# Two 76-node sub-windows per chunk for the near segment sums, f32 one-hots built directly, and accumulator clearing moved to ScalarE

A Trainium2 kernel in raw Bass, reviewed for correctness before it was run.

## The reference

~~~python
import numpy as np
import jax
import jax.numpy as jnp
def _softmax(x, axis=-1):
    return jax.nn.softmax(x, axis=axis)
def _gelu(x):
    return jax.nn.gelu(x, approximate=True)
def _silu(x):
    return jax.nn.silu(x)
def _sigmoid(x):
    return jax.nn.sigmoid(x)
def _layernorm(x, axis=-1, eps=1e-05):
    m = jnp.mean(x, axis=axis, keepdims=True)
    v = jnp.var(x, axis=axis, keepdims=True)
    return (x - m) / jnp.sqrt(v + eps)
def _scatter_add(tgt, idx, src, axis=0):
    return tgt.at[idx].add(src)
def _segment_sum(src, seg, n):
    return jax.ops.segment_sum(src, seg, n)
kernel_name = 'mk_gnn_resnorm_d2_gnn_r8_540b69'
def setup_inputs(seed: int=0):
    np.random.seed(seed)
    _w = jnp.asarray
    def _rec_inputs():
        import jax
        import jax.numpy as jnp
        _gk = jax.random.key(seed)
        x = -0.0001079 + 1 * jax.random.normal(jax.random.fold_in(_gk, 1), (12500, 32), jnp.float32)
        _s = jax.random.randint(jax.random.fold_in(_gk, 2), (100000,), 0, 12500, jnp.int32)
        _d = jax.random.randint(jax.random.fold_in(_gk, 3), (100000,), 0, 12500, jnp.int32)
        _loop = jnp.arange(12500, dtype=jnp.int32)
        src = jnp.concatenate([_s, _d, _loop])
        dst = jnp.concatenate([_d, _s, _loop])
        _o = jnp.argsort(dst, stable=True)
        src = src[_o]
        dst = dst[_o]
        edge_attr_32 = 0.000216709 + 1.00012 * jax.random.normal(jax.random.fold_in(_gk, 11), (212500, 32), jnp.float32)
        edge_attr_4 = 0.000714719 + 1.00021 * jax.random.normal(jax.random.fold_in(_gk, 12), (212500, 4), jnp.float32)
        return (x, src, dst, edge_attr_32, edge_attr_4)
    x, src, dst, edge_attr_32, edge_attr_4 = _rec_inputs()
    def _L0_gnn_setup():
        import jax, jax.numpy as jnp
        import numpy as np
        NUM_NODES = 12500
        EMB_DIM = 32
        NUM_EDGES = 200000
        key = jax.random.key(seed)
        k1, k2 = jax.random.split(key)
        edge_index = jax.random.randint(k1, (2, NUM_EDGES), 0, NUM_NODES, dtype=jnp.int64)
        embedding_weight = jax.random.normal(k2, (NUM_NODES, EMB_DIM), dtype=jnp.float32)
        return {'edge_index': edge_index, 'embedding_weight': embedding_weight}
    _L0_gnn_all = _L0_gnn_setup()
    _L0_gnn_in = {k: v for k, v in _L0_gnn_all.items() if k in ()}
    del _L0_gnn_all
    def _L1_gnn_setup():
        import jax, jax.numpy as jnp
        import numpy as np
        MUL = 8
        N_NODES = 12500
        N_EDGES = 100000
        EDGE_DIM = 32
        MLP_DIM = 64
        W_NUMEL = 4 * MUL * MUL
        ALPHA = 0.25
        C110 = 1.0 / np.sqrt(3.0)
        SI_SCALE = 1.0 / np.sqrt(MUL)
        key = jax.random.key(seed)
        ks = jax.random.split(key, 10)
        node_attr = jax.random.normal(ks[0], (N_NODES, 4 * MUL), dtype=jnp.float32)
        edge_index = jax.random.randint(ks[1], (2, N_EDGES), 0, N_NODES, dtype=jnp.int64)
        edge_sh = jax.random.normal(ks[2], (N_EDGES, 4), dtype=jnp.float32)
        edge_feat = jax.random.normal(ks[3], (N_EDGES, EDGE_DIM), dtype=jnp.float32)
        W1 = jax.random.normal(ks[4], (EDGE_DIM, MLP_DIM), dtype=jnp.float32) / np.sqrt(EDGE_DIM)
        b1 = jnp.zeros((MLP_DIM,), dtype=jnp.float32)
        W2 = jax.random.normal(ks[5], (MLP_DIM, W_NUMEL), dtype=jnp.float32) / np.sqrt(MLP_DIM)
        b2 = jnp.zeros((W_NUMEL,), dtype=jnp.float32)
        si_w0 = jax.random.normal(ks[6], (MUL, MUL), dtype=jnp.float32)
        si_w1 = jax.random.normal(ks[7], (MUL, MUL), dtype=jnp.float32)
        return {'node_attr': node_attr, 'edge_index': edge_index, 'edge_sh': edge_sh, 'edge_feat': edge_feat, 'W1': W1, 'b1': b1, 'W2': W2, 'b2': b2, 'si_w0': si_w0, 'si_w1': si_w1}
    _L1_gnn_all = _L1_gnn_setup()
    _L1_gnn_in = {k: v for k, v in _L1_gnn_all.items() if k in ('W1', 'b1', 'W2', 'b2', 'si_w0', 'si_w1')}
    del _L1_gnn_all
    return {'x': x, 'src': src, 'dst': dst, 'edge_attr_32': edge_attr_32, 'edge_attr_4': edge_attr_4, 'L1_gnn_W1': _L1_gnn_in['W1'], 'L1_gnn_b1': _L1_gnn_in['b1'], 'L1_gnn_W2': _L1_gnn_in['W2'], 'L1_gnn_b2': _L1_gnn_in['b2'], 'L1_gnn_si_w0': _L1_gnn_in['si_w0'], 'L1_gnn_si_w1': _L1_gnn_in['si_w1']}
def reference(x, src, dst, edge_attr_32, edge_attr_4, L1_gnn_W1, L1_gnn_b1, L1_gnn_W2, L1_gnn_b2, L1_gnn_si_w0, L1_gnn_si_w1):
    import jax
    import jax.numpy as jnp
    def _L0_gnn_ref(edge_index, embedding_weight):
        import jax, jax.numpy as jnp
        import numpy as np
        NUM_NODES = 12500
        EMB_DIM = 32
        NUM_EDGES = 200000
        row, col = (edge_index[0], edge_index[1])
        n = embedding_weight.shape[0]
        ones = jnp.ones(row.shape[0], dtype=embedding_weight.dtype)
        deg = jax.ops.segment_sum(ones, col, num_segments=n)
        deg_inv_sqrt = jnp.where(deg > 0, jax.lax.rsqrt(jnp.maximum(deg, 1.0)), 0.0)
        norm = deg_inv_sqrt[row] * deg_inv_sqrt[col]
        msgs = embedding_weight[row] * norm[:, None]
        out = jax.ops.segment_sum(msgs, col, num_segments=n)
        return out
    def _L1_gnn_ref(node_attr, edge_index, edge_sh, edge_feat, W1, b1, W2, b2, si_w0, si_w1):
        import jax, jax.numpy as jnp
        import numpy as np
        MUL = 8
        N_NODES = 12500
        N_EDGES = 100000
        EDGE_DIM = 32
        MLP_DIM = 64
        W_NUMEL = 4 * MUL * MUL
        ALPHA = 0.25
        C110 = 1.0 / np.sqrt(3.0)
        SI_SCALE = 1.0 / np.sqrt(MUL)
        n = node_attr.shape[0]
        e = edge_sh.shape[0]
        h = jax.nn.relu(edge_feat @ W1 + b1)
        w = (h @ W2 + b2).reshape(e, 4, MUL, MUL)
        w_000, w_011, w_101, w_110 = (w[:, 0], w[:, 1], w[:, 2], w[:, 3])
        s = node_attr[:, :MUL]
        v = node_attr[:, MUL:].reshape(n, MUL, 3)
        src, dst = (edge_index[0], edge_index[1])
        s_e = s[src]
        v_e = v[src]
        sh0 = edge_sh[:, 0]
        sh1 = edge_sh[:, 1:4]
        m0 = ALPHA * (jnp.einsum('ei,eio->eo', s_e * sh0[:, None], w_000) + C110 * jnp.einsum('eim,em,eio->eo', v_e, sh1, w_110))
        m1 = ALPHA * (jnp.einsum('ei,em,eio->eom', s_e, sh1, w_011) + jnp.einsum('eim,eio->eom', v_e * sh0[:, None, None], w_101))
        out0 = jax.ops.segment_sum(m0, dst, num_segments=n)
        out1 = jax.ops.segment_sum(m1.reshape(e, MUL * 3), dst, num_segments=n).reshape(n, MUL, 3)
        out0 = out0 + SI_SCALE * (s @ si_w0)
        out1 = out1 + SI_SCALE * jnp.einsum('nim,io->nom', v, si_w1)
        return jnp.concatenate([out0, out1.reshape(n, MUL * 3)], axis=-1)
    edge_index = jnp.stack([src, dst])
    x = _layernorm(x + _L0_gnn_ref(edge_index, x), axis=-1)
    x = _layernorm(x + _L1_gnn_ref(x, edge_index, edge_attr_4, edge_attr_32, L1_gnn_W1, L1_gnn_b1, L1_gnn_W2, L1_gnn_b2, L1_gnn_si_w0, L1_gnn_si_w1), axis=-1)
    return x
_drawn_inputs = setup_inputs
def setup_inputs(seed=0):
    import zlib
    import numpy as np
    out = dict(_drawn_inputs(seed))
    spreads = {'L1_gnn_b1': (0.0, 0.1), 'L1_gnn_b2': (0.0, 0.1)}
    factors = {}
    for name, (base, spread) in spreads.items():
        noise = np.random.default_rng([zlib.crc32(name.encode()), seed]).standard_normal(out[name].shape)
        drawn = base * np.exp(spread * noise) if base else spread * noise
        out[name] = jnp.asarray(drawn.astype(out[name].dtype))
    for name, factor in factors.items():
        out[name] = (out[name] * factor).astype(out[name].dtype)
    return out
~~~

## The kernel before

This version passed the check below.

Parts that the change does not touch are left out, as marked.

~~~python
from contextlib import ExitStack
import concourse.bass as bass
from concourse import mybir
F32 = mybir.dt.float32
BF16 = mybir.dt.bfloat16
I32 = mybir.dt.int32
ALU = mybir.AluOpType
ACT = mybir.ActivationFunctionType
AX_X = mybir.AxisListType.X
RMAX = bass.bass_isa.ReduceOp.max
P = 128
TPG = 4
GPC = 4
TPC = TPG * GPC
LW = 144
D3 = 96
TWIN = 16
WIDE = 512
D = 32
MUL = 8
HID = 64
WN = 4 * MUL * MUL
M0 = MUL
M1 = 9 * MUL
DM = M1 - M0
ALPHA = 0.25
C110 = 1.0 / 3.0 ** 0.5
SI_SCALE = 1.0 / MUL ** 0.5
EPS = 1e-5
def gnn_program(nc, x_d, src_d, dst_d, first_d, efT_d, sh_d, w1_d, b1_d, w2_d, si_d, out_d):
    n_out = out_d.shape[0]
    NPAD = x_d.shape[0]
    NP = NPAD // P
    CHUNKS = src_d.shape[0]
    TILES = CHUNKS * TPC
    GROUPS = CHUNKS * GPC
    WIDES = -(-(n_out + LW) // WIDE)
    SUMW = WIDES * WIDE
    NC = P
    PIECES = 8
    CPP = NC // PIECES
    PW = CPP * D
    BPP = PW // P
    PAIRS = CHUNKS // 2
    SPLITS = 4
    SC = NC // SPLITS
    assert CHUNKS % 2 == 0 and CHUNKS >= 8 and n_out + LW <= SUMW and PW == 512 and NC * D3 <= 2 * SUMW
    ctx = ExitStack()
    with ctx:
        def sb(name, shape, dt=F32):
            return ctx.enter_context(nc.sbuf_tensor(name, shape, dt))
        def sem(name):
            return ctx.enter_context(nc.semaphore(name))
        y_d = nc.dram_tensor("scaled_x_table", (NPAD, D3), BF16).ap()
        x1_d = nc.dram_tensor("x1_table", (NPAD, D), F32).ap()
# ... lines 56 to 70 left out
        rel_b = sb("rel_b", [P, TILES], BF16)
        part_i = sb("part_i", [P, TILES], I32)
        rel_tile = part_i[:].bitcast(F32)
        first_tile_i = sumT_all[:, 0:TILES].bitcast(I32)
        hi, lo = (sumT_all[:, (6 + v) * TILES // 2:(7 + v) * TILES // 2].bitcast(BF16) for v in range(2))
        first_i = sb("first_i", [P, GROUPS], I32)
        first_f = sb("first_f", [P, CHUNKS])
        prod_all = sb("prod_all", [P, 2, TPG, 6, MUL, MUL])
        prod = [prod_all[:, b] for b in range(2)]
        lane = sb("lane", [P, LW, TPC], BF16)
        tile_i = prod_all[0:CHUNKS, 1].rearrange("p t c i o -> p (t c i o)")[:, 0:TPC].bitcast(I32)
        node_i = prod_all[0:CHUNKS, 1].rearrange("p t c i o -> p (t c i o)")[:, 256:512].bitcast(I32)
        node_f = prod_all[0:CHUNKS, 1].rearrange("p t c i o -> p (t c i o)")[:, 1152:1408]
        part2_i = prod_all[0:CHUNKS, 1].rearrange("p t c i o -> p (t c i o)")[:, 512:768].bitcast(I32)
        hi2 = prod_all[0:CHUNKS, 1].rearrange("p t c i o -> p (t c i o)")[:, 768:896].bitcast(BF16)
        lo2 = prod_all[0:CHUNKS, 1].rearrange("p t c i o -> p (t c i o)")[:, 896:1024].bitcast(BF16)
# ... lines 87 to 104 left out
        idx = [sb(f"idx{k}", [P, TPC], I32) for k in range(2)]
        yg = [sb(f"yg{k}", [P, TPC, D3], BF16) for k in range(2)]
        xg = [yg[k][:].rearrange("p t f -> p (t f)").bitcast(F32)[:, 0:TPC * D].rearrange("p (t f) -> p t f", f=D)
              for k in range(2)]
        sh = [sb(f"sh{k}", [P, TPC, 4]) for k in range(2)]
        efT = [sb(f"efT{k}", [P, TPG * P]) for k in range(2)]
        oh = [sb(f"oh{k}", [P, LW, TPC], BF16) for k in range(2)]
        ohf = sb("ohf", [P, TPC, LW])
        feat = [sb(f"feat{k}", [P, TPC, 3, MUL]) for k in range(2)]
        vec = [sb(f"vec{k}", [P, TPC, 3, MUL]) for k in range(2)]
        dots = sb("dots", [P, TPC, MUL, 3])
        hT = [sb(f"hT{b}", [P, TPG * P]) for b in range(2)]
        msg = [sb(f"msg{k}", [P, TPC, M1]) for k in range(2)]
        wide_lane = sb("wide_lane", [P, WIDE])
# ... lines 119 to 122 left out
        ohlo = q_sb[:, 0:64, :].rearrange("p c f -> p (c f)").bitcast(BF16)
        oht = z_sb[:, 64:128, :].rearrange("p c f -> p (c f)").bitcast(BF16).rearrange(
            "p (b t w) -> p b t w", b=4, w=TWIN)
        ps = ctx.enter_context(nc.psum_tensor("ps", [P, 8, 512], F32))
        ps_w = [ps[:, 2 * b:2 * b + 2, :].rearrange("p a (t n) -> p (a t) n", t=2) for b in range(2)]
        ps_h = [ps[:, 4 + b, :] for b in range(2)]
        ps_sum = [ps[0:m, 6:8, 0:LW] for m in (D3, DM)]
        ps_wide = [ps[0:m, 7, :] for m in (D3, DM)]
        ps_deg = ps[0:NP, 7, 0:NC]
        ps_count = ps[0:CHUNKS, 6, 0:TPC * TWIN]
        s_in = sem("s_in")
        s_xin = sem("s_xin")
        s_win = sem("s_win")
# ... lines 136 to 147 left out
        s_degree = sem("s_degree")
        s_root = sem("s_root")
        s_w2x = sem("s_w2x")
        s_table = [sem("s_y_table"), sem("s_x1_table")]
        s_idx = [[sem(f"s_idx{l}_{k}") for k in range(2)] for l in range(2)]
        s_begun = [sem(f"s_begun{l}") for l in range(2)]
        s_warm = sem("s_warm")
        s_ohf = sem("s_ohf")
        s_split = [sem("s_split_vector"), sem("s_split_scalar")]
        s_edge = [sem(f"s_edge{k}") for k in range(2)]
        s_g = [[sem(f"s_g{l}_{k}") for k in range(2)] for l in range(2)]
        s_oh = [sem(f"s_oh{l}") for l in range(2)]
        s_sum = [sem(f"s_sum{l}") for l in range(2)]
        s_acc = [sem(f"s_acc{l}") for l in range(2)]
# ... lines 162 to 191 left out
        def _(sp):
            sp.dma_start(dst_i[:], dst_d).then_inc(s_in, 16)
            sp.dma_start(first_tile_i, dst_d[0:1, :].to_broadcast([P, TILES])).then_inc(s_in, 16)
            sp.dma_start(first_i[:], first_d.to_broadcast([P, GROUPS])).then_inc(s_in, 16)
            sp.dma_start(tile_i, dst_d[0:1, :].rearrange("o (n t) -> (o n) t", t=TPC)).then_inc(s_in, 16)
# ... lines 197 to 253 left out
        def _(pool):
            pool.iota(lane_i[:], [[1, WIDE]], base=0, channel_multiplier=0).then_inc(s_pool_c, 1)
            pool.memset(ident[:], 0.0).then_inc(s_pool_c, 1)
            pool.wait_ge(s_pool_c, 2)
            pool.affine_select(out=ident[:], in_=ident[:], compare_op=ALU.not_equal, fill=1.0, base=0,
                               pattern=[[-1, P]], channel_multiplier=1).then_inc(s_pool_c, 1)
            pool.memset(zero_b[:], 0.0).then_inc(s_pool_c, 1)
            pool.memset(ones_at[:], 0.0).then_inc(s_pool_c, 1)
            pool.wait_ge(s_pool_c, 5)
            pool.memset(ones_at[:, CHUNKS:CHUNKS + 1], 1.0).then_inc(s_pool_c, 1)
            pool.memset(parts[:], 0.0).then_inc(s_pool_c, 1)
            for j in range(3):
                pool.wait_ge(s_pool_c, 7 + j)
                pool.affine_select(out=parts[:], in_=parts[:], compare_op=ALU.not_equal, fill=1.0, base=-D * j,
                                   pattern=[[-1, D]], channel_multiplier=1).then_inc(s_pool_c, 1)
            pool.memset(places[:], 0.0).then_inc(s_pool_c, 1)
            def place(made, cols, base, pattern):
                pool.wait_ge(s_pool_c, made)
                pool.affine_select(out=places[:, cols], in_=places[:, cols], compare_op=ALU.not_equal, fill=1.0, base=base,
                                   pattern=pattern, channel_multiplier=1).then_inc(s_pool_c, 1)
            place(11, slice(0, MUL), 0, [[-1, MUL]])
            place(12, slice(0, MUL), -MUL, [[-1, MUL]])
            place(13, slice(MUL, D), -2 * MUL, [[-1, MUL], [-MUL, 3]])
            place(14, slice(MUL, D), -5 * MUL, [[-1, MUL], [-MUL, 3]])
            pool.wait_ge(s_pool_c, 15)
            for b in range(2):
                pool.memset(hT[b][HID:P, :], 0.0).then_inc(s_hT1, 1)
                pool.wait_ge(s_hT1, 2 * b + 1)
                pool.memset(hT[b][HID:HID + 1, :], 1.0).then_inc(s_hT1, 1)
                pool.wait_ge(s_hT1, 2 * b + 2)
            pool.wait_ge(s_offsets, 4)
            pool.partition_all_reduce(spans[:], span[:], P, RMAX).then_inc(s_span, 1)
            pool.wait_ge(s_idx[0][0], 16)
            pool.indirect_dma_start(xg[0][:, 0, :], None, x_d,
                                    bass.IndirectOffsetOnAxis(ap=idx[0][:, 0:1], axis=0)).then_inc(s_warm, 16)
            pool.wait_ge(s_warm, 16)
            def gather(layer, k, i, rows, table):
                pool.wait_ge(s_idx[layer][k], 16 * i + 16)
                if not isinstance(i, int):
                    if layer == 0:
                        pool.wait_ge(s_sum[0], 2 * i + k - 1)
                    else:
                        pool.wait_ge(s_ft, 2 * (2 * i + k - 1))
                        pool.wait_ge(s_scal, 2 * (2 * i + k - 1))
                elif layer == 0:
                    pool.wait_ge(s_table[0], 16 * SPLITS)
                else:
                    pool.wait_ge(s_sum[0], CHUNKS)
                    pool.wait_ge(s_table[1], 16 * PIECES)
                pool.sem_inc(s_begun[layer], 1)
                for t in range(TPC):
# ... lines 305 to 315 left out
        def _(act):
            act.wait_ge(s_maxdeg, 1)
            act.activation(root[0:NP, :], root[0:NP, :], ACT.Sqrt).then_inc(s_root, 1)
            for q in range(SPLITS):
                c = slice(q * SC, (q + 1) * SC)
                for part in range(2):
                    act.wait_ge(s_split[0], 3 * q + part + 1)
                    act.activation(y3[0:NP, c, D * part:D * (part + 1)], z_sb[0:NP, c, :],
                                   ACT.Copy).then_inc(s_split[1], 1)
            def squares_and_deviations(layer):
                for q in range(PIECES):
                    act.wait_ge(s_cen[layer], q + 1)
                    act.activation(node_cols(q_sb, q), node_cols(z_sb, q), ACT.Square).then_inc(s_sq[layer], 1)
                act.wait_ge(s_var[layer], PIECES)
                act.activation(var[0:NP, :], var[0:NP, :], ACT.Sqrt, bias=eps[0:NP, :],
                               scale=1.0 / D).then_inc(s_std[layer], 1)
            squares_and_deviations(0)
            for q in range(PIECES):
                act.wait_ge(s_xt, q + 1)
                act.activation(x1T[:, q % 2, :, 0:NP],
                               ps_h[0].rearrange("p (b n) -> p b n", b=BPP)[:, :, 0:NP], ACT.Copy).then_inc(s_xtc, 1)
                act.wait_ge(s_si, q + 1)
                act.activation(node_cols(x_sb, q), ps_h[1][0:NP, :].rearrange("p (c f) -> p c f", f=D),
                               ACT.Copy).then_inc(s_sic, 1)
            def rectify(g):
                b = g % 2
                act.wait_ge(s_h, g + 1)
                if g == 0:
                    act.wait_ge(s_win, 64)
                    act.wait_ge(s_hT1, 4)
                if g >= 2:
                    act.wait_ge(s_w, g - 1)
                act.activation(hT[b][0:HID, :], ps_h[b][0:HID, :], ACT.Relu, bias=b1[:]).then_inc(s_relu, 1)
            def scalars(n):
                k = n % 2
                act.wait_ge(s_g[1][k], 16 * TPC * (n // 2 + 1))
                if n >= 2:
                    act.wait_ge(s_prod, 2 * GPC * (n - 1))
                act.activation(feat[k][:, :, 0::2, :], xg[k][:, :, 0:MUL].unsqueeze(2).to_broadcast([P, TPC, 2, MUL]),
                               ACT.Copy).then_inc(s_scal, 1)
                act.activation(vec[k][:].rearrange("p t m i -> p t i m"),
                               xg[k][:, :, MUL:D].rearrange("p t (i m) -> p t i m", m=3), ACT.Copy).then_inc(s_scal, 1)
            def one_hots_f32(n):
                act.wait_ge(s_oh[1], n + 1)
                if n >= 1:
                    act.wait_ge(s_sum[1], n)
                act.activation(ohf[:].rearrange("p t w -> p w t"), oh[n % 2][:], ACT.Copy).then_inc(s_ohf, 1)
            act.wait_ge(s_near, 1)
            all_near = act.value_load(near[0:1, 0:1], min_val=0, max_val=1)
            def rectified(near_sums):
                for n in range(CHUNKS):
                    rectify(GPC * n)
                    scalars(n)
                    rectify(GPC * n + 1)
                    rectify(GPC * n + 2)
                    rectify(GPC * n + 3)
                    if near_sums:
                        one_hots_f32(n)
            with act.If(all_near == 1):
                rectified(True)
            with act.Else():
                rectified(False)
            squares_and_deviations(1)
        @block.tensor
        def _(pe):
            ohhi_v = ohhi[:, 0:NP * TPC].rearrange("p (c t) -> p c t", t=TPC)
            ohlo_v = ohlo[:, 0:NC * TPC].rearrange("p (c t) -> p c t", t=TPC)
            ohhi_w = ohhi[:, 2048:2048 + NP * TPC].rearrange("p (c t) -> p c t", t=TPC)
            ohlo_w = ohlo[:, 2048:2048 + NC * TPC].rearrange("p (c t) -> p c t", t=TPC)
            pe.wait_ge(s_pool_c, 15)
            pe.wait_ge(s_near, 1)
            all_near = pe.value_load(near[0:1, 0:1], min_val=0, max_val=1)
            pe.matmul(ps_deg, zero_b[:, 0:NP], zero_b[:, 0:NC], start=True, stop=False)
            with pe.If(all_near == 1):
                for n in range(CHUNKS):
# ... lines 391 to 395 left out
                    if n % 4 == 3:
                        mm.then_inc(s_tmm, 1)
                for i in range(TWIN):
                    a, b = ((ohhi_v, ohlo_v), (ohhi_w, ohlo_w))[i % 2]
                    pe.wait_ge(s_ndoh, 3 * i + 10)
                    for t in range(TPC):
                        mm = pe.matmul(ps_deg, a[0:CHUNKS, :, t], b[0:CHUNKS, :, t], start=False, stop=False)
                    mm.then_inc(s_ndmm, 1)
            with pe.Else():
                with pe.Fori(0, PAIRS) as i:
                    for k, (a, b) in enumerate(((ohhi_v, ohlo_v), (ohhi_w, ohlo_w))):
                        pe.wait_ge(s_doh, 4 * i + 2 * k + 6)
                        for t in range(TPC):
                            mm = pe.matmul(ps_deg, a[:, :, t], b[:, :, t], start=False, stop=False)
                        mm.then_inc(s_dmm, 1)
            pe.matmul(ps_deg, zero_b[:, 0:NP], zero_b[:, 0:NC], start=False, stop=True).then_inc(s_degree, 1)
            def window_sums(layer, rows, n):
                k = n % 2
                if layer == 0:
                    pe.wait_ge(s_g[0][k], 16 * TPC * (n // 2 + 1))
                    pe.wait_ge(s_oh[0], n + 1)
                else:
                    pe.wait_ge(s_msg, 2 * n + 2)
                    pe.wait_ge(s_ohf, n + 1)
                if n >= 2:
                    pe.wait_ge(s_acc[layer], n - 1)
                for t in range(TPC):
                    mm = pe.matmul(ps_sum[layer][:, k, :], rows[:, t, :], oh[k][:, :, t] if layer == 0 else ohf[:, t, :],
                                   start=(t == 0), stop=(t == TPC - 1))
                mm.then_inc(s_sum[layer], 1)
            def wide_sums(layer, rows, n, landed):
                HALVES = TPC // 2
                with pe.Fori(0, WIDES) as v:
                    if layer == 0:
                        pe.wait_ge(s_g[0][landed[0]], landed[1])
                    else:
                        pe.wait_ge(s_msg, 2 * n + 2)
                    for m in range(HALVES):
                        pe.wait_ge(s_woh[layer], n * (WIDES * HALVES) + v * HALVES + m + 1)
                        for t in range(2):
                            mm = pe.matmul(ps_wide[layer], rows[:, 2 * m + t, :], wide_oh[layer][:, t, :],
                                           start=(m == 0 and t == 0), stop=(m == HALVES - 1 and t == 1))
                        mm.then_inc(s_wmm[layer], 1)
                pe.wait_ge(s_wmm[layer], (n + 1) * (WIDES * HALVES) + 1)
                pe.sem_inc(s_sum[layer], 1)
            def sums_to_rows(layer):
                pe.wait_ge(s_acc[layer], CHUNKS)
                for q in range(PIECES):
                    if q >= 4:
                        pe.wait_ge(s_ld[layer], q - 3)
                    for c in range(CPP):
                        col = q * CPP + c
                        mm = pe.matmul(ps[0:NP, q % 4, c * D:(c + 1) * D], sumT[layer][:, col:NPAD:NC],
                                       parts[0:D3, :] if layer == 0 else places[0:DM, :], start=True, stop=True)
                    mm.then_inc(s_tr[layer], 1)
            with pe.If(all_near == 1):
                for n in range(CHUNKS):
# ... lines 453 to 461 left out
            for q in range(PIECES):
# ... lines 463 to 465 left out
                for b in range(BPP):
                    mm = pe.transpose(ps_h[0][:, b * P:b * P + NP],
                                      node_cols(q_sb, q).rearrange("p c f -> p (c f)")[:, b * P:(b + 1) * P],
                                      ident[0:NP, 0:NP])
                mm.then_inc(s_xt, 1)
                pe.wait_ge(s_xtc, q + 1)
                if q >= 1:
                    pe.wait_ge(s_sic, q)
                for b in range(BPP):
                    mm = pe.matmul(ps_h[1][0:NP, b * P:(b + 1) * P], x1T[:, q % 2, b, 0:NP], si[:],
                                   start=True, stop=True)
                mm.then_inc(s_si, 1)
            pe.wait_ge(s_sic, PIECES)
            def hidden(g, k, j, edges, first):
                if j == 0:
# ... lines 481 to 484 left out
            def weights(g, j, first):
# ... lines 486 to 488 left out
                for t in range(TPG):
                    mm = pe.matmul(ps_w[j % 2][:, t, :], hT[j % 2][:, t * P:(t + 1) * P],
                                   w2t[:].rearrange("p c o i -> p (c o i)"), start=True, stop=True)
                mm.then_inc(s_w, 1)
            def message_rows(n):
                return msg[n % 2][:, :, M0:M1]
            def chunk(n, k, edges, at, sums):
                g = GPC * n
                for j in range(GPC):
# ... lines 498 to 517 left out
        def _(dve):
            steps = [0]
            def step(ins):
                steps[0] += 1
                ins.then_inc(s_dve_c, 1)
                dve.wait_ge(s_dve_c, steps[0])
            dve.wait_ge(s_in, 64)
            step(dve.tensor_copy(dst_f[:], dst_i[:]))
            step(dve.tensor_copy(rel_tile, first_tile_i))
            dve.tensor_copy(first_f[:], first_i[:, ::GPC]).then_inc(s_dve_c, 1)
            steps[0] += 1
            step(dve.tensor_tensor(rel_tile, dst_f[:], rel_tile, ALU.subtract))
            dve.tensor_reduce(span[:, 2:3], rel_tile, AX_X, ALU.max).then_inc(s_offsets, 1)
            step(dve.tensor_reduce(near_f[:, 1:2], rel_tile, AX_X, ALU.min))
            step(dve.tensor_tensor(rel.rearrange("p (n t) -> p n t", t=TPC),
                                   dst_f[:].rearrange("p (n t) -> p n t", t=TPC),
                                   first_f[:].unsqueeze(2).to_broadcast([P, CHUNKS, TPC]), ALU.subtract))
            step(dve.tensor_reduce(near_f[:, 0:1], rel, AX_X, ALU.min))
            dve.tensor_reduce(span[:, 0:1], rel, AX_X, ALU.max).then_inc(s_offsets, 1)
            dve.tensor_scalar(span[:, 1:2], near_f[:, 0:1], -1.0, None, ALU.mult).then_inc(s_offsets, 1)
            dve.tensor_scalar(span[:, 3:4], near_f[:, 1:2], -1.0, None, ALU.mult).then_inc(s_offsets, 1)
            dve.wait_ge(s_pool_c, 1)
            step(dve.tensor_copy(lane_f[:], lane_i[:]))
            step(dve.tensor_copy(lane[:], lane_f[:, 0:LW].unsqueeze(2).to_broadcast([P, LW, TPC])))
            dve.tensor_copy(rel_b[:], rel).then_inc(s_dve_c, 1)
            steps[0] += 1
            dve.wait_ge(s_span, 1)
            step(dve.tensor_scalar(near_f[:, 0:1], spans[:, 0:1], LW - 0.5, None, ALU.is_le))
            step(dve.tensor_scalar(near_f[:, 1:2], spans[:, 2:3], TWIN - 0.5, None, ALU.is_le))
            step(dve.tensor_scalar(spans[:, 1:2], spans[:, 1:2], spans[:, 3:4], None, ALU.max))
            step(dve.tensor_scalar(near_f[:, 2:3], spans[:, 1:2], 0.5, None, ALU.is_le))
            step(dve.tensor_tensor(near_f[:, 0:1], near_f[:, 0:1], near_f[:, 1:2], ALU.mult))
            step(dve.tensor_tensor(near_f[:, 2:3], near_f[:, 0:1], near_f[:, 2:3], ALU.mult))
            dve.tensor_copy(near[:], near_f[:, 2:3]).then_inc(s_near, 1)
            dve.wait_ge(s_near, 1)
            all_near = dve.value_load(near[0:1, 0:1], min_val=0, max_val=1)
            def halves(t, k):
                return t[:, 2048 * k:2048 * (k + 1)].rearrange("p (c t) -> p c t", t=TPC)
            def degree_one_hots(i, k, n):
                cols = slice(n * TPC, n * TPC + TPC) if isinstance(n, int) else bass.ds(n * TPC, TPC)
                for v, m, oht in ((hi, NP, ohhi), (lo, NC, ohlo)):
                    dve.tensor_tensor(halves(oht, k)[:, 0:m, :], v[:, cols].unsqueeze(1).to_broadcast([P, m, TPC]),
                                      lane[:, 0:m, :], ALU.is_equal).then_inc(s_doh, 1)
            with dve.If(all_near == 1):
                for i in range(CHUNKS // 4):
                    if i >= 4:
                        dve.wait_ge(s_tmm, i - 3)
                    dve.tensor_tensor(oht[:, i % 4],
                                      rel_tile[:, 4 * TPC * i:4 * TPC * (i + 1)].unsqueeze(2).to_broadcast(
                                          [P, 4 * TPC, TWIN]),
                                      lane_f[:, 0:TWIN].unsqueeze(1).to_broadcast([P, 4 * TPC, TWIN]),
                                      ALU.is_equal).then_inc(s_toh, 1)
                dve.tensor_tensor(node_f.rearrange("p (t w) -> p t w", w=TWIN),
                                  tile_i.unsqueeze(2).to_broadcast([CHUNKS, TPC, TWIN]),
                                  lane_f[0:CHUNKS, 0:TWIN].unsqueeze(1).to_broadcast([CHUNKS, TPC, TWIN]),
                                  ALU.add).then_inc(s_ndoh, 1)
                dve.wait_ge(s_ndoh, 1)
                dve.tensor_copy(node_i, node_f).then_inc(s_ndoh, 1)
                dve.wait_ge(s_ndoh, 2)
                dve.tensor_scalar(part2_i, node_i, 7, None, ALU.logical_shift_right).then_inc(s_ndoh, 1)
                dve.wait_ge(s_ndoh, 3)
                dve.tensor_copy(hi2, part2_i).then_inc(s_ndoh, 1)
                dve.wait_ge(s_ndoh, 4)
                dve.tensor_scalar(part2_i, node_i, P - 1, None, ALU.bitwise_and).then_inc(s_ndoh, 1)
                dve.wait_ge(s_ndoh, 5)
                dve.tensor_copy(lo2, part2_i).then_inc(s_ndoh, 1)
# ... lines 584 to 627 left out
            def scaled_rest(q, part):
# ... lines 629 to 631 left out
                dve.tensor_tensor(out, z_sb[0:NP, c, :], y3[0:NP, c, D * part:D * (part + 1)],
                                  ALU.subtract).then_inc(s_split[0], 1)
            for q in range(SPLITS):
                scaled(q)
                for part in range(2):
                    scaled_rest(q, part)
            dve.wait_ge(s_win, 64)
            dve.wait_ge(s_pool_c, 3)
            dve.memset(eps[:], EPS).then_inc(s_w2x, 1)
            dve.tensor_scalar(w2[:], w2[:], ALPHA, None, ALU.mult).then_inc(s_w2x, 1)
            dve.wait_ge(s_w2x, 2)
            dve.tensor_scalar(w2[:, 128:192], w2[:, 128:192], C110, None, ALU.mult).then_inc(s_w2x, 1)
            dve.scalar_tensor_tensor(out=si[:], in0=si[:], scalar=SI_SCALE, in1=ident[:], op0=ALU.mult,
                                     op1=ALU.add).then_inc(s_w2x, 1)
            dve.wait_ge(s_w2x, 4)
            w2v = w2[:].rearrange("p (c i o) -> p c i o", c=4, i=MUL)
            dve.tensor_copy(w2t[:, 0:2].rearrange("p c o i -> p c i o"), w2v[:, 1:3]).then_inc(s_w2x, 1)
            dve.tensor_copy(w2t[:, 2:4].rearrange("p c o i -> p c i o"), w2v[:, 0:4:3]).then_inc(s_w2x, 1)
            def tiles(t, n, count, at=0):
                if isinstance(n, int):
                    return t[:, n * TPC + at:n * TPC + at + count]
                return t[:, bass.ds(n * TPC + at, count)]
            def one_hots(layer, n):
                k = n % 2
                if n >= 2:
                    dve.wait_ge(s_sum[0] if layer == 0 else s_ohf, n - 1)
                dve.tensor_tensor(oh[k][:], rel_b[:, n * TPC:(n + 1) * TPC].unsqueeze(1).to_broadcast([P, LW, TPC]),
                                  lane[:], ALU.is_equal).then_inc(s_oh[layer], 1)
            def load_base(n):
                return dve.value_load(first_i[0:1, GPC * n:GPC * n + 1], min_val=0, max_val=n_out)
            def add_sums(layer, n, base):
                dve.wait_ge(s_sum[layer], n + 1)
                if n >= 1:
                    dve.wait_ge(s_acc[layer], n)
                at = bass.ds(base, LW)
                dve.tensor_tensor(sumT[layer][:, at], sumT[layer][:, at], ps_sum[layer][:, n % 2, :],
                                  ALU.add).then_inc(s_acc[layer], 1)
            def add_wide_sums(layer, n, reduced=None):
                HALVES = TPC // 2
                chain = (1 + 2 * WIDES) * n
                if layer == 1:
                    dve.wait_ge(s_red, reduced)
                dve.wait_ge(s_wadd[layer], chain)
                dve.tensor_copy(wide_lane[:], lane_f[:]).then_inc(s_wadd[layer], 1)
                with dve.Fori(0, WIDES) as v:
                    dve.wait_ge(s_wadd[layer], chain + 2 * v + 1)
                    for m in range(HALVES):
                        made = n * (WIDES * HALVES) + v * HALVES + m
                        dve.wait_ge(s_wmm[layer], made + 1)
                        dve.tensor_tensor(wide_oh[layer], tiles(dst_f, n, 2, 2 * m).unsqueeze(2).to_broadcast([P, 2, WIDE]),
                                          wide_lane[:].unsqueeze(1).to_broadcast([P, 2, WIDE]),
                                          ALU.is_equal).then_inc(s_woh[layer], 1)
                    dve.wait_ge(s_woh[layer], made + 1)
                    dve.tensor_scalar(wide_lane[:], wide_lane[:], float(WIDE), None,
                                      ALU.add).then_inc(s_wadd[layer], 1)
                    dve.wait_ge(s_wmm[layer], made + 2)
                    at = bass.ds(v * WIDE, WIDE)
                    dve.tensor_tensor(sumT[layer][:, at], sumT[layer][:, at], ps_wide[layer], ALU.add).then_inc(s_wadd[layer], 1)
                dve.wait_ge(s_wadd[layer], chain + 2 * WIDES + 1)
                dve.sem_inc(s_acc[layer], 1)
            def normalise(layer):
                made = [0]
                def link(ins):
                    made[0] += 1
                    ins.then_inc(s_node[layer], 1)
                    return made[0]
                def cols(t, q):
                    return t[0:NP, q * CPP:(q + 1) * CPP]
                def spread(t, q):
                    return cols(t, q).unsqueeze(2).to_broadcast([NP, CPP, D])
                for q in range(PIECES):
                    dve.wait_ge(s_tr[layer], q + 1)
                    rows = ps[0:NP, q % 4, :].rearrange("p (c f) -> p c f", f=D)
                    other, op = (spread(dinv, q), ALU.mult) if layer == 0 else (node_cols(x_sb, q), ALU.add)
                    if layer == 1 and q == 0:
                        dve.wait_ge(s_sic, PIECES)
                    dve.tensor_tensor(node_cols(z_sb, q), rows, other, op).then_inc(s_ld[layer], 1)
                if layer == 0:
                    for q in range(PIECES):
# ... lines 711 to 721 left out
                for q in range(PIECES):
                    dve.tensor_tensor(node_cols(z_sb, q), node_cols(z_sb, q), spread(mean, q),
                                      ALU.subtract).then_inc(s_cen[layer], 1)
                for q in range(PIECES):
                    dve.wait_ge(s_sq[layer], q + 1)
                    dve.tensor_reduce(cols(var, q), node_cols(q_sb, q), AX_X, ALU.add).then_inc(s_var[layer], 1)
                dve.wait_ge(s_std[layer], 1)
                last = link(dve.reciprocal(root[0:NP, :], var[0:NP, :]))
                dve.wait_ge(s_node[layer], last)
                for q in range(PIECES):
                    dve.tensor_tensor(node_cols(q_sb, q), node_cols(z_sb, q), spread(root, q),
                                      ALU.mult).then_inc(s_row[layer], 1)
            for layer in range(2):
                dve.sem_inc(s_wmm[layer], 1)
            dve.wait_ge(s_table[0], 16 * SPLITS)
            dve.memset(sumT[0], 0.0).then_inc(s_zero, 1)
            with dve.If(all_near == 1):
                one_hots(0, 0)
                one_hots(0, 1)
                dve.wait_ge(s_zero, 1)
                for n in range(CHUNKS):
                    add_sums(0, n, load_base(n))
                    if n + 2 < CHUNKS:
                        one_hots(0, n + 2)
            with dve.Else():
                dve.wait_ge(s_zero, 1)
                add_wide_sums(0, 0)
                with dve.Fori(1, PAIRS) as i:
                    add_wide_sums(0, 2 * i - 1)
                    add_wide_sums(0, 2 * i)
                add_wide_sums(0, CHUNKS - 1)
            normalise(0)
            dve.wait_ge(s_tr[0], PIECES)
            dve.memset(sumT[1], 0.0).then_inc(s_zero, 1)
            dve.wait_ge(s_zero, 2)
            def features(n, k, landed, edges, first):
                dve.wait_ge(s_g[1][k], landed)
                dve.wait_ge(s_edge[k], edges)
                if not first:
                    dve.wait_ge(s_prod, 2 * GPC * n)
                    dve.wait_ge(s_ft, 2 * n)
                dve.tensor_tensor(dots[:], xg[k][:, :, MUL:D].rearrange("p t (i m) -> p t i m", m=3),
                                  sh[k][:, :, 1:4].unsqueeze(2).to_broadcast([P, TPC, MUL, 3]),
                                  ALU.mult).then_inc(s_ft, 1)
                dve.wait_ge(s_ft, 2 * n + 1)
                dve.tensor_reduce(feat[k][:, :, 1, :], dots[:], AX_X, ALU.add).then_inc(s_ft, 1)
            def products(n, k, j, first):
                g = GPC * n + j
# ... lines 770 to 786 left out
            def reduce_products(n, k, j):
                g = GPC * n + j
                dve.wait_ge(s_prod, 2 * g + 2)
                dve.tensor_reduce(
                    msg[k][:, TPG * j:TPG * (j + 1), 0:6 * MUL],
                    prod[j % 2].rearrange("p t c o i -> p t (c o) i"),
                    AX_X, ALU.add).then_inc(s_red, 1)
            def messages(n, k):
                dve.wait_ge(s_red, GPC * n + GPC)
                dve.tensor_tensor(msg[k][:, :, 2 * MUL:6 * MUL], msg[k][:, :, 2 * MUL:6 * MUL],
                                  sh[k][:, :, 0:1].to_broadcast([P, TPC, 4 * MUL]), ALU.mult).then_inc(s_msg, 1)
                dve.tensor_tensor(msg[k][:, :, 6 * MUL:M1].rearrange("p t (m o) -> p t m o", m=3),
                                  msg[k][:, :, 0:MUL].unsqueeze(2).to_broadcast([P, TPC, 3, MUL]),
                                  sh[k][:, :, 1:4].unsqueeze(3).to_broadcast([P, TPC, 3, MUL]),
                                  ALU.mult).then_inc(s_msg, 1)
            def edge_chunk(n, k, landed, edges, at, near_sums):
# ... lines 803 to 805 left out
                features(n, k, landed, edges, first)
                dve.wait_ge(s_ft, 2 * n + 2)
                dve.wait_ge(s_scal, 2 * n + 2)
                if at >= 2:
                    dve.wait_ge(s_sum[1], n - 1)
                if near_sums and at >= 1:
                    base = load_base(n - 1)
                for j in range(GPC):
                    products(n, k, j, first and j < 2)
                    if j >= 1:
                        reduce_products(n, k, j - 1)
                    if not near_sums and j == 1 and at >= 1:
                        add_wide_sums(1, n - 1, GPC * n + 1)
                    if near_sums and j == 3 and at >= 1:
                        add_sums(1, n - 1, base)
                reduce_products(n, k, GPC - 1)
                messages(n, k)
            with dve.If(all_near == 1):
                for n in range(CHUNKS):
                    edge_chunk(n, n % 2, 16 * TPC * (n // 2 + 1), 32 * (n // 2) + 32, n, True)
                add_sums(1, CHUNKS - 1, load_base(CHUNKS - 1))
            with dve.Else():
                for k in range(2):
                    edge_chunk(k, k, 16 * TPC, 32, k, False)
                with dve.Fori(1, PAIRS) as i:
                    for k in range(2):
                        edge_chunk(2 * i + k, k, 16 * TPC * i + 16 * TPC, 32 * i + 32, 2, False)
                add_wide_sums(1, CHUNKS - 1, GPC * CHUNKS)
            normalise(1)
def kernel(**inputs):
# ... lines 836 to 879 left out
    args = [nc.dram_tensor(f"in_{name}", a.shape, mybir.dt.from_np(a.dtype), kind="ExternalInput").ap()
            for name, a in arrays.items()]
    out = nc.dram_tensor("out_rows", (n, D), F32, kind="ExternalOutput").ap()
# ... lines 883 to 886 left out
~~~

## The change

The near path used one 144-node window per 2048-edge chunk. It now uses two 76-node windows of eight tiles each, which roughly halves the one-hot and matmul columns. VectorE writes the layer-1 one-hots in float32 itself, so the ScalarE conversion and the `ohf` buffer go away. ScalarE clears `sumT` by copying a broadcast zero, the warm-up gather is dropped, and `scalars(n)` moves behind two `rectify` calls.

~~~diff
--- before.py
+++ after.py
@@ -11,9 +11,11 @@
 P = 128
 TPG = 4
 GPC = 4
 TPC = TPG * GPC
-LW = 144
+SPC = 2
+TPS = TPC // SPC
+SW = 76
 D3 = 96
 TWIN = 16
 WIDE = 512
 D = 32
@@ -33,9 +35,9 @@
     NP = NPAD // P
     CHUNKS = src_d.shape[0]
     TILES = CHUNKS * TPC
     GROUPS = CHUNKS * GPC
-    WIDES = -(-(n_out + LW) // WIDE)
+    WIDES = -(-(n_out + SW) // WIDE)
     SUMW = WIDES * WIDE
     NC = P
     PIECES = 8
     CPP = NC // PIECES
@@ -43,9 +45,9 @@
     BPP = PW // P
     PAIRS = CHUNKS // 2
     SPLITS = 4
     SC = NC // SPLITS
-    assert CHUNKS % 2 == 0 and CHUNKS >= 8 and n_out + LW <= SUMW and PW == 512 and NC * D3 <= 2 * SUMW
+    assert CHUNKS % 2 == 0 and CHUNKS >= 8 and n_out + SW <= SUMW and PW == 512 and NC * D3 <= 2 * SUMW
     ctx = ExitStack()
     with ctx:
         def sb(name, shape, dt=F32):
             return ctx.enter_context(nc.sbuf_tensor(name, shape, dt))
@@ -73,12 +75,12 @@
         rel_tile = part_i[:].bitcast(F32)
         first_tile_i = sumT_all[:, 0:TILES].bitcast(I32)
         hi, lo = (sumT_all[:, (6 + v) * TILES // 2:(7 + v) * TILES // 2].bitcast(BF16) for v in range(2))
         first_i = sb("first_i", [P, GROUPS], I32)
-        first_f = sb("first_f", [P, CHUNKS])
+        first_f = sb("first_f", [P, CHUNKS * SPC])
         prod_all = sb("prod_all", [P, 2, TPG, 6, MUL, MUL])
         prod = [prod_all[:, b] for b in range(2)]
-        lane = sb("lane", [P, LW, TPC], BF16)
+        lane = sb("lane", [P, NC, TPC], BF16)
         tile_i = prod_all[0:CHUNKS, 1].rearrange("p t c i o -> p (t c i o)")[:, 0:TPC].bitcast(I32)
         node_i = prod_all[0:CHUNKS, 1].rearrange("p t c i o -> p (t c i o)")[:, 256:512].bitcast(I32)
         node_f = prod_all[0:CHUNKS, 1].rearrange("p t c i o -> p (t c i o)")[:, 1152:1408]
         part2_i = prod_all[0:CHUNKS, 1].rearrange("p t c i o -> p (t c i o)")[:, 512:768].bitcast(I32)
@@ -107,10 +109,11 @@
         xg = [yg[k][:].rearrange("p t f -> p (t f)").bitcast(F32)[:, 0:TPC * D].rearrange("p (t f) -> p t f", f=D)
               for k in range(2)]
         sh = [sb(f"sh{k}", [P, TPC, 4]) for k in range(2)]
         efT = [sb(f"efT{k}", [P, TPG * P]) for k in range(2)]
-        oh = [sb(f"oh{k}", [P, LW, TPC], BF16) for k in range(2)]
-        ohf = sb("ohf", [P, TPC, LW])
+        oh_all = [sb(f"oh{k}", [P, TPC, SW]) for k in range(2)]
+        oh = [[o[:].rearrange("p t w -> p (t w)")[:, 0:TPC * SW // 2].bitcast(BF16).rearrange("p (t w) -> p t w", t=TPC)
+               for o in oh_all], [o[:] for o in oh_all]]
         feat = [sb(f"feat{k}", [P, TPC, 3, MUL]) for k in range(2)]
         vec = [sb(f"vec{k}", [P, TPC, 3, MUL]) for k in range(2)]
         dots = sb("dots", [P, TPC, MUL, 3])
         hT = [sb(f"hT{b}", [P, TPG * P]) for b in range(2)]
@@ -125,9 +128,9 @@
             "p (b t w) -> p b t w", b=4, w=TWIN)
         ps = ctx.enter_context(nc.psum_tensor("ps", [P, 8, 512], F32))
         ps_w = [ps[:, 2 * b:2 * b + 2, :].rearrange("p a (t n) -> p (a t) n", t=2) for b in range(2)]
         ps_h = [ps[:, 4 + b, :] for b in range(2)]
-        ps_sum = [ps[0:m, 6:8, 0:LW] for m in (D3, DM)]
+        ps_sum = [ps[0:m, 6:8, 0:SPC * SW].rearrange("p k (s w) -> p k s w", s=SPC) for m in (D3, DM)]
         ps_wide = [ps[0:m, 7, :] for m in (D3, DM)]
         ps_deg = ps[0:NP, 7, 0:NC]
         ps_count = ps[0:CHUNKS, 6, 0:TPC * TWIN]
         s_in = sem("s_in")
@@ -150,10 +153,8 @@
         s_w2x = sem("s_w2x")
         s_table = [sem("s_y_table"), sem("s_x1_table")]
         s_idx = [[sem(f"s_idx{l}_{k}") for k in range(2)] for l in range(2)]
         s_begun = [sem(f"s_begun{l}") for l in range(2)]
-        s_warm = sem("s_warm")
-        s_ohf = sem("s_ohf")
         s_split = [sem("s_split_vector"), sem("s_split_scalar")]
         s_edge = [sem(f"s_edge{k}") for k in range(2)]
         s_g = [[sem(f"s_g{l}_{k}") for k in range(2)] for l in range(2)]
         s_oh = [sem(f"s_oh{l}") for l in range(2)]
@@ -282,12 +283,8 @@
                 pool.memset(hT[b][HID:HID + 1, :], 1.0).then_inc(s_hT1, 1)
                 pool.wait_ge(s_hT1, 2 * b + 2)
             pool.wait_ge(s_offsets, 4)
             pool.partition_all_reduce(spans[:], span[:], P, RMAX).then_inc(s_span, 1)
-            pool.wait_ge(s_idx[0][0], 16)
-            pool.indirect_dma_start(xg[0][:, 0, :], None, x_d,
-                                    bass.IndirectOffsetOnAxis(ap=idx[0][:, 0:1], axis=0)).then_inc(s_warm, 16)
-            pool.wait_ge(s_warm, 16)
             def gather(layer, k, i, rows, table):
                 pool.wait_ge(s_idx[layer][k], 16 * i + 16)
                 if not isinstance(i, int):
                     if layer == 0:
@@ -321,8 +318,14 @@
                 for part in range(2):
                     act.wait_ge(s_split[0], 3 * q + part + 1)
                     act.activation(y3[0:NP, c, D * part:D * (part + 1)], z_sb[0:NP, c, :],
                                    ACT.Copy).then_inc(s_split[1], 1)
+            def clear_sums(layer):
+                act.activation(sumT[layer], zero_b[0:sumT[layer].shape[0], 0:1].to_broadcast([sumT[layer].shape[0], SUMW]),
+                               ACT.Copy).then_inc(s_zero, 1)
+            act.wait_ge(s_pool_c, 15)
+            act.wait_ge(s_table[0], 16 * SPLITS)
+            clear_sums(0)
             def squares_and_deviations(layer):
                 for q in range(PIECES):
                     act.wait_ge(s_cen[layer], q + 1)
                     act.activation(node_cols(q_sb, q), node_cols(z_sb, q), ACT.Square).then_inc(s_sq[layer], 1)
@@ -354,28 +357,16 @@
                 act.activation(feat[k][:, :, 0::2, :], xg[k][:, :, 0:MUL].unsqueeze(2).to_broadcast([P, TPC, 2, MUL]),
                                ACT.Copy).then_inc(s_scal, 1)
                 act.activation(vec[k][:].rearrange("p t m i -> p t i m"),
                                xg[k][:, :, MUL:D].rearrange("p t (i m) -> p t i m", m=3), ACT.Copy).then_inc(s_scal, 1)
-            def one_hots_f32(n):
-                act.wait_ge(s_oh[1], n + 1)
-                if n >= 1:
-                    act.wait_ge(s_sum[1], n)
-                act.activation(ohf[:].rearrange("p t w -> p w t"), oh[n % 2][:], ACT.Copy).then_inc(s_ohf, 1)
-            act.wait_ge(s_near, 1)
-            all_near = act.value_load(near[0:1, 0:1], min_val=0, max_val=1)
-            def rectified(near_sums):
-                for n in range(CHUNKS):
-                    rectify(GPC * n)
-                    scalars(n)
-                    rectify(GPC * n + 1)
-                    rectify(GPC * n + 2)
-                    rectify(GPC * n + 3)
-                    if near_sums:
-                        one_hots_f32(n)
-            with act.If(all_near == 1):
-                rectified(True)
-            with act.Else():
-                rectified(False)
+            act.wait_ge(s_tr[0], PIECES)
+            clear_sums(1)
+            for n in range(CHUNKS):
+                rectify(GPC * n)
+                rectify(GPC * n + 1)
+                scalars(n)
+                rectify(GPC * n + 2)
+                rectify(GPC * n + 3)
             squares_and_deviations(1)
         @block.tensor
         def _(pe):
             ohhi_v = ohhi[:, 0:NP * TPC].rearrange("p (c t) -> p c t", t=TPC)
@@ -412,17 +403,16 @@
             def window_sums(layer, rows, n):
                 k = n % 2
                 if layer == 0:
                     pe.wait_ge(s_g[0][k], 16 * TPC * (n // 2 + 1))
-                    pe.wait_ge(s_oh[0], n + 1)
                 else:
                     pe.wait_ge(s_msg, 2 * n + 2)
-                    pe.wait_ge(s_ohf, n + 1)
+                pe.wait_ge(s_oh[layer], n + 1)
                 if n >= 2:
-                    pe.wait_ge(s_acc[layer], n - 1)
+                    pe.wait_ge(s_acc[layer], SPC * (n - 1))
                 for t in range(TPC):
-                    mm = pe.matmul(ps_sum[layer][:, k, :], rows[:, t, :], oh[k][:, :, t] if layer == 0 else ohf[:, t, :],
-                                   start=(t == 0), stop=(t == TPC - 1))
+                    mm = pe.matmul(ps_sum[layer][:, k, t // TPS, :], rows[:, t, :], oh[layer][k][:, t, :],
+                                   start=(t % TPS == 0), stop=(t % TPS == TPS - 1))
                 mm.then_inc(s_sum[layer], 1)
             def wide_sums(layer, rows, n, landed):
                 HALVES = TPC // 2
                 with pe.Fori(0, WIDES) as v:
@@ -438,9 +428,9 @@
                         mm.then_inc(s_wmm[layer], 1)
                 pe.wait_ge(s_wmm[layer], (n + 1) * (WIDES * HALVES) + 1)
                 pe.sem_inc(s_sum[layer], 1)
             def sums_to_rows(layer):
-                pe.wait_ge(s_acc[layer], CHUNKS)
+                pe.wait_ge(s_acc[layer], SPC * CHUNKS)
                 for q in range(PIECES):
                     if q >= 4:
                         pe.wait_ge(s_ld[layer], q - 3)
                     for c in range(CPP):
@@ -523,27 +513,27 @@
                 dve.wait_ge(s_dve_c, steps[0])
             dve.wait_ge(s_in, 64)
             step(dve.tensor_copy(dst_f[:], dst_i[:]))
             step(dve.tensor_copy(rel_tile, first_tile_i))
-            dve.tensor_copy(first_f[:], first_i[:, ::GPC]).then_inc(s_dve_c, 1)
+            dve.tensor_copy(first_f[:], first_i[:, ::GPC // SPC]).then_inc(s_dve_c, 1)
             steps[0] += 1
             step(dve.tensor_tensor(rel_tile, dst_f[:], rel_tile, ALU.subtract))
             dve.tensor_reduce(span[:, 2:3], rel_tile, AX_X, ALU.max).then_inc(s_offsets, 1)
             step(dve.tensor_reduce(near_f[:, 1:2], rel_tile, AX_X, ALU.min))
-            step(dve.tensor_tensor(rel.rearrange("p (n t) -> p n t", t=TPC),
-                                   dst_f[:].rearrange("p (n t) -> p n t", t=TPC),
-                                   first_f[:].unsqueeze(2).to_broadcast([P, CHUNKS, TPC]), ALU.subtract))
+            step(dve.tensor_tensor(rel.rearrange("p (n t) -> p n t", t=TPS),
+                                   dst_f[:].rearrange("p (n t) -> p n t", t=TPS),
+                                   first_f[:].unsqueeze(2).to_broadcast([P, CHUNKS * SPC, TPS]), ALU.subtract))
             step(dve.tensor_reduce(near_f[:, 0:1], rel, AX_X, ALU.min))
             dve.tensor_reduce(span[:, 0:1], rel, AX_X, ALU.max).then_inc(s_offsets, 1)
             dve.tensor_scalar(span[:, 1:2], near_f[:, 0:1], -1.0, None, ALU.mult).then_inc(s_offsets, 1)
             dve.tensor_scalar(span[:, 3:4], near_f[:, 1:2], -1.0, None, ALU.mult).then_inc(s_offsets, 1)
             dve.wait_ge(s_pool_c, 1)
             step(dve.tensor_copy(lane_f[:], lane_i[:]))
-            step(dve.tensor_copy(lane[:], lane_f[:, 0:LW].unsqueeze(2).to_broadcast([P, LW, TPC])))
+            step(dve.tensor_copy(lane[:], lane_f[:, 0:NC].unsqueeze(2).to_broadcast([P, NC, TPC])))
             dve.tensor_copy(rel_b[:], rel).then_inc(s_dve_c, 1)
             steps[0] += 1
             dve.wait_ge(s_span, 1)
-            step(dve.tensor_scalar(near_f[:, 0:1], spans[:, 0:1], LW - 0.5, None, ALU.is_le))
+            step(dve.tensor_scalar(near_f[:, 0:1], spans[:, 0:1], SW - 0.5, None, ALU.is_le))
             step(dve.tensor_scalar(near_f[:, 1:2], spans[:, 2:3], TWIN - 0.5, None, ALU.is_le))
             step(dve.tensor_scalar(spans[:, 1:2], spans[:, 1:2], spans[:, 3:4], None, ALU.max))
             step(dve.tensor_scalar(near_f[:, 2:3], spans[:, 1:2], 0.5, None, ALU.is_le))
             step(dve.tensor_tensor(near_f[:, 0:1], near_f[:, 0:1], near_f[:, 1:2], ALU.mult))
@@ -653,20 +643,23 @@
                 return t[:, bass.ds(n * TPC + at, count)]
             def one_hots(layer, n):
                 k = n % 2
                 if n >= 2:
-                    dve.wait_ge(s_sum[0] if layer == 0 else s_ohf, n - 1)
-                dve.tensor_tensor(oh[k][:], rel_b[:, n * TPC:(n + 1) * TPC].unsqueeze(1).to_broadcast([P, LW, TPC]),
-                                  lane[:], ALU.is_equal).then_inc(s_oh[layer], 1)
-            def load_base(n):
-                return dve.value_load(first_i[0:1, GPC * n:GPC * n + 1], min_val=0, max_val=n_out)
-            def add_sums(layer, n, base):
+                    dve.wait_ge(s_sum[layer], n - 1)
+                dve.tensor_tensor(oh[layer][k], rel_b[:, n * TPC:(n + 1) * TPC].unsqueeze(2).to_broadcast([P, TPC, SW]),
+                                  lane_f[:, 0:SW].unsqueeze(1).to_broadcast([P, TPC, SW]),
+                                  ALU.is_equal).then_inc(s_oh[layer], 1)
+            def load_bases(n):
+                cols = [GPC * n + v * GPC // SPC for v in range(SPC)]
+                return [dve.value_load(first_i[0:1, c:c + 1], min_val=0, max_val=n_out) for c in cols]
+            def add_sums(layer, n, bases):
                 dve.wait_ge(s_sum[layer], n + 1)
-                if n >= 1:
-                    dve.wait_ge(s_acc[layer], n)
-                at = bass.ds(base, LW)
-                dve.tensor_tensor(sumT[layer][:, at], sumT[layer][:, at], ps_sum[layer][:, n % 2, :],
-                                  ALU.add).then_inc(s_acc[layer], 1)
+                for v in range(SPC):
+                    if n or v:
+                        dve.wait_ge(s_acc[layer], SPC * n + v)
+                    at = bass.ds(bases[v], SW)
+                    dve.tensor_tensor(sumT[layer][:, at], sumT[layer][:, at], ps_sum[layer][:, n % 2, v, :],
+                                      ALU.add).then_inc(s_acc[layer], 1)
             def add_wide_sums(layer, n, reduced=None):
                 HALVES = TPC // 2
                 chain = (1 + 2 * WIDES) * n
                 if layer == 1:
@@ -687,9 +680,9 @@
                     dve.wait_ge(s_wmm[layer], made + 2)
                     at = bass.ds(v * WIDE, WIDE)
                     dve.tensor_tensor(sumT[layer][:, at], sumT[layer][:, at], ps_wide[layer], ALU.add).then_inc(s_wadd[layer], 1)
                 dve.wait_ge(s_wadd[layer], chain + 2 * WIDES + 1)
-                dve.sem_inc(s_acc[layer], 1)
+                dve.sem_inc(s_acc[layer], SPC)
             def normalise(layer):
                 made = [0]
                 def link(ins):
                     made[0] += 1
@@ -732,16 +725,14 @@
                     dve.tensor_tensor(node_cols(q_sb, q), node_cols(z_sb, q), spread(root, q),
                                       ALU.mult).then_inc(s_row[layer], 1)
             for layer in range(2):
                 dve.sem_inc(s_wmm[layer], 1)
-            dve.wait_ge(s_table[0], 16 * SPLITS)
-            dve.memset(sumT[0], 0.0).then_inc(s_zero, 1)
             with dve.If(all_near == 1):
                 one_hots(0, 0)
                 one_hots(0, 1)
                 dve.wait_ge(s_zero, 1)
                 for n in range(CHUNKS):
-                    add_sums(0, n, load_base(n))
+                    add_sums(0, n, load_bases(n))
                     if n + 2 < CHUNKS:
                         one_hots(0, n + 2)
             with dve.Else():
                 dve.wait_ge(s_zero, 1)
@@ -750,10 +741,8 @@
                     add_wide_sums(0, 2 * i - 1)
                     add_wide_sums(0, 2 * i)
                 add_wide_sums(0, CHUNKS - 1)
             normalise(0)
-            dve.wait_ge(s_tr[0], PIECES)
-            dve.memset(sumT[1], 0.0).then_inc(s_zero, 1)
             dve.wait_ge(s_zero, 2)
             def features(n, k, landed, edges, first):
                 dve.wait_ge(s_g[1][k], landed)
                 dve.wait_ge(s_edge[k], edges)
@@ -808,23 +797,23 @@
                 dve.wait_ge(s_scal, 2 * n + 2)
                 if at >= 2:
                     dve.wait_ge(s_sum[1], n - 1)
                 if near_sums and at >= 1:
-                    base = load_base(n - 1)
+                    bases = load_bases(n - 1)
                 for j in range(GPC):
                     products(n, k, j, first and j < 2)
                     if j >= 1:
                         reduce_products(n, k, j - 1)
                     if not near_sums and j == 1 and at >= 1:
                         add_wide_sums(1, n - 1, GPC * n + 1)
                     if near_sums and j == 3 and at >= 1:
-                        add_sums(1, n - 1, base)
+                        add_sums(1, n - 1, bases)
                 reduce_products(n, k, GPC - 1)
                 messages(n, k)
             with dve.If(all_near == 1):
                 for n in range(CHUNKS):
                     edge_chunk(n, n % 2, 16 * TPC * (n // 2 + 1), 32 * (n // 2) + 32, n, True)
-                add_sums(1, CHUNKS - 1, load_base(CHUNKS - 1))
+                add_sums(1, CHUNKS - 1, load_bases(CHUNKS - 1))
             with dve.Else():
                 for k in range(2):
                     edge_chunk(k, k, 16 * TPC, 32, k, False)
                 with dve.Fori(1, PAIRS) as i:
~~~

## The check

The check is the build for the chip, then a run in the instruction-level simulator with its race detector on. The run must end, and the outputs must be finite and agree with the reference within bounds. The ways it can end:

A. it passes
B. a data race: two accesses to the same memory (SBUF, PSUM or DRAM) that nothing orders, a PSUM bank conflict among them
C. a semaphore race: a wait that different increments can meet, or an increment or clear that is not ordered with a wait and can change what the wait sees
D. deadlock or hang: instructions wait on each other for ever, whether the build finds the cycle, the simulator stops, or the run times out
E. NaN or inf turns up in an output or on the way
F. wrong values: finite, but they differ from the reference by more than the check allows
G. a read of memory that was never written or still holds another tile's data, or an access out of bounds
H. the build refuses the kernel: no space, an operand or instruction that the hardware rules do not allow, or a check of the builder such as low-precision accumulation
I. the chip stops the program with an error

## The review, before the run

**Sizes.** With 12500 nodes, 212500 edges and 2048 edges per chunk, CHUNKS is 104, NPAD is 12544, WIDES stays 25 and SUMW is 12800. `n_out + SW` is 12576, so the highest window stays inside. SBUF use falls: two `oh` tensors of 4864 bytes replace two of 4608 plus the 9216-byte `ohf`. `lane` shrinks to NC = 128 rows, the most `lane[:, 0:m, :]` takes.

**Window indices.** `first_i[:, ::GPC // SPC]` has stride 2 and gives 208 entries. Entry 2n+v is group 4n+2v, the first of tiles 16n+8v onward. This matches `TPS = 8` in `rel` and the columns `GPC * n + v * GPC // SPC` (4n and 4n+2) in `load_bases`. Each window holds 1024 sorted edges at mean degree 17, about 60 nodes with a deviation near 2, so 76 is ample. If not, `near` falls to the wide path. Offsets below 76 are exact in `rel_b`.

**PSUM.** Each bank of `ps_sum` holds two 76-column groups. The start at t = 8 clears the whole bank's written bits, but the first group closed at t = 7 and its data stays (the PSUM page of the Trainium skill says a start clears bits, not data). `sums_to_rows` already packs many start/stop groups per bank. VectorE reads only after `s_sum`, raised on t = 15.

**s_acc.** `add_sums` raises it twice per chunk and the wide path adds `SPC`. The final wait is 208 on both paths. `window_sums(n)` waits `SPC * (n - 1)`, meaning chunk n-2 is fully added, which frees bank 6 + n%2. The two overlapping adds are chained by `s_acc >= SPC * n + v`.

**oh_all.** Layer 0 uses the bf16 view of the first half (608 words) and layer 1 the whole tensor. Reuse at n waits `s_sum[layer] >= n - 1`, so matmuls n-2 are finished. Layer 1 begins after VectorE waited `s_sum[0] >= 104`. The wait cannot block in layer 1, because `add_sums(1, n-2)` in the previous `edge_chunk` already waited for the same value. `window_sums` now takes `s_oh[layer] >= n + 1` in both layers.

**Clearing.** `sumT` shares storage with early index scratch and evidently with `y3`.
- `clear_sums(0)` waits for all four table DMAs (`s_table[0] >= 64`). Those follow VectorE's last `s_split[0]`, and so its earlier scratch reads.
- `zero_b` is covered by `s_pool_c >= 15`, the exact total.
- `clear_sums(1)` waits `s_tr[0] >= 8`, after TensorE's last read of `sumT[0]`.
- VectorE waits `s_zero` at 1 and 2 before its adds. Both increments come from ScalarE in order.

**ScalarE order.** `rectify(4n+1)` needs `s_h >= 4n+2` and `s_w >= 4n`. Weights 4n-1 need products 4n-3, all from chunk n-1. `window_sums(1, n-1)` needs messages and one-hots of chunk n-1 and adds through n-3. None needs `scalars(n)`, so no cycle forms. On the wide path, `add_wide_sums` runs after products 4n+1. TensorE therefore must already have issued weights 4n+1, and hence hidden 4n+1, before the wide sums.

**Removed waits.** TensorE still sees ScalarE through `s_relu`, and VectorE through `s_scal`. The warm gather only wrote rows that the first real gather overwrites. VectorE still waits every `s_tr[0]` inside `normalise(0)`.

**Operands.** Mixed bf16/f32 `tensor_tensor` inputs already occur in `scaled_rest`. A ScalarE copy from a step-0 source already occurs in `scalars`, and 12800 elements is within the limit. Layer 0 multiplies bf16 by bf16 and layer 1 f32 by f32.

**Least trusted place.** `clear_sums(0)` moves the first clear off VectorE, so any omitted alias of `sumT_all` that VectorE still uses after its last split would now race. The visible later work (`w2`, `si`, `rel_b`, `lane_f`) looks dedicated: `lane_f` is read in layer 1, after both clears. `zero_b` must also have at least 96 partitions and remain unused for anything else, which its whole-tensor memset suggests.

Chances: A 83%, B 5%, C 1%, D 3%, E 1%, F 2%, G 2%, H 3%, I 0%.

Forecast: A

## The result

The version passed the check. It also gave the right result on a Trainium2 chip.

## Why

The passing run and the right result on the chip show that the version holds for the inputs tried. The explanation below comes from the printed code. No run with a part left out is shown, so every slip named here is not run.

**Two groups in one PSUM bank.** A chunk now accumulates two 76-column groups in bank 6 + n % 2. The loop issues t = 0 to 7 and then t = 8 to 15, with `start=(t % TPS == 0), stop=(t % TPS == TPS - 1)`. The PSUM page of the Trainium skill says that a starting matmul clears the written bits of the whole bank on its quadrants but leaves the data. When t = 8 starts, the first group has already closed at t = 7, so nothing more is added to it. Alternating the tiles between the two windows would have kept both groups open, and the second start would have made the first group's next matmul overwrite its partial sum.

**Reuse of the bank.** VectorE reads both halves only after `dve.wait_ge(s_sum[layer], n + 1)`, and `s_sum` rises on the matmul of t = 15. TensorE returns to the bank after `pe.wait_ge(s_acc[layer], SPC * (n - 1))`. For n = 2 that is 2, meaning both adds of chunk 0. With the old `n - 1` it would be 1, and this wait would cover only the first half of chunk 0.

**Overlapping adds in `sumT`.** Two neighbouring windows can share columns, because a 76-wide window covers about 60 nodes. The line `dve.wait_ge(s_acc[layer], SPC * n + v)` counts exactly the adds before it, so each read of `sumT` follows the earlier write. The final wait is 208 for 104 chunks. The wide path matches it with `dve.sem_inc(s_acc[layer], SPC)`. Leaving that increment at 1 would have ended at 104 and hung `sums_to_rows` on that path.

**Two column counts that must agree.** `first_i[:, ::GPC // SPC]` takes every second group, and `load_bases` reads groups 4n and 4n + 2. Both name the first node of tiles 16n and 16n + 8. A disagreement would put the sums of the affected windows at the wrong nodes.

**One buffer, two dtypes.** Both views of `oh_all` share storage. From n = 2 on, `one_hots` waits `s_sum[layer] >= n - 1`. Before layer 1 on the near path, VectorE has passed the last `add_sums(0, ...)`, which waits for `s_sum[0] >= 104`, so the layer-0 matmuls are finished.

**Clearing on ScalarE.** The clear was formerly in VectorE's own stream and now crosses engines.
- `clear_sums(0)` waits for `s_table[0]` at 64, the wait the memset had.
- `clear_sums(1)` waits for `s_tr[0]` at 8, after TensorE's last read of `sumT[0]`.
- VectorE waits `s_zero` at 1 and at 2 before it adds.

The position matters. Behind the chunk loop, the second clear would have hung: ScalarE would stop inside the loop, at the latest in `scalars(2)` on `s_prod >= 8`, while VectorE would stop at `dve.wait_ge(s_zero, 2)` before any product.

**Moved `scalars`.** `scalars(n)` now stands behind `rectify(4n + 1)`, which needs `s_w >= 4n`. That is the weights through chunk n - 1, so this wait does not depend on `scalars(n)`. Its other wait, `s_h >= 4n + 2`, rests on TensorE code that is partly left out.

**Not settled.** The result does not say which branch of `all_near` ran, so the other branch may not have been exercised. Parts of the bodies of `hidden`, `weights` and TensorE's `chunk`, and the definition of `sumT_all`, are left out, so the order inside them rests on the pass.

## On a chip

A simulator pass leaves open the timing of the engines on silicon. The PSUM page of the Trainium skill says the written bits in PSUM persist between kernels; the window groups guard against this by opening each with a starting matmul, as the code shows. Here the chip run also gave the right result.

## The review in hindsight

The forecast was right. The deciding steps were the PSUM argument, "the first group closed at t = 7 and its data stays", and the count "The final wait is 208 on both paths". Together they close the two places where a split into sub-windows most easily fails. The step-by-step treatment of the clears, with `s_table[0] >= 64`, `s_tr[0] >= 8` and `s_zero` at 1 and 2, covered the printed waits of the cross-engine move; aliases of `sumT_all` in the left-out lines stayed open, as the review said.

One remark in the closing paragraph was loose. It asks that `zero_b` "remain unused for anything else", yet the printed `pe.matmul(ps_deg, zero_b[:, 0:NP], zero_b[:, 0:NC], start=True, stop=False)` uses it. That use is a read, so it does no harm; what matters is that nothing writes it later. This point did not change the outcome. The remark that "`lane_f` is read in layer 1, after both clears" is sound: its values must survive both clears, so the read in `one_hots(0, 0)`, which may now run before or beside the first clear, does not meet them either.

## What to carry to other kernels

When one accumulation group becomes several in the same PSUM bank, check that each closes before the next starts, because a start clears the written bits of the whole bank on its quadrants. When one step becomes several increments, recompute every wait and every alternative branch's increment on that semaphore, and work one trip out with numbers. When a clear moves to another engine, carry its old wait along, and check that a semaphore also orders it after the old engine's own earlier accesses to that memory, that every user of the cleared buffer waits for it, and that the new engine can reach it without waiting for work that comes after that wait.
